# Carrying the last routed pair's scatter from the middle stage into the FFN stage, with double-buffered slot indices and the split gate/up buffers placed in `wp_h`

A Trainium2 kernel in raw Bass, reviewed for correctness before it was run.

## The reference

~~~python
import numpy as np
import jax
import jax.numpy as jnp
def _softmax(x, axis=-1):
    return jax.nn.softmax(x, axis=axis)
def _gelu(x):
    return jax.nn.gelu(x, approximate=True)
def _silu(x):
    return jax.nn.silu(x)
def _sigmoid(x):
    return jax.nn.sigmoid(x)
def _layernorm(x, axis=-1, eps=1e-05):
    m = jnp.mean(x, axis=axis, keepdims=True)
    v = jnp.var(x, axis=axis, keepdims=True)
    return (x - m) / jnp.sqrt(v + eps)
def _scatter_add(tgt, idx, src, axis=0):
    return tgt.at[idx].add(src)
def _segment_sum(src, seg, n):
    return jax.ops.segment_sum(src, seg, n)
kernel_name = 'mk_adaln_d1_jaxref_r4_9e13ce'
def setup_inputs(seed: int=0):
    np.random.seed(seed)
    _w = jnp.asarray
    def _L0_attn_setup():
        import jax, jax.numpy as jnp
        import numpy as np
        B, SQ, H = (2, 512, 512)
        NH = 16
        HN = H // NH
        key = jax.random.key(seed)
        ks = jax.random.split(key, 6)
        query = jax.random.normal(ks[0], (B, SQ, H), dtype=jnp.float32)
        k_in = jax.random.normal(ks[1], (B, SQ, H), dtype=jnp.float32)
        v_in = jax.random.normal(ks[2], (B, SQ, H), dtype=jnp.float32)
        Wqkv = jax.random.normal(ks[3], (3 * H, H), dtype=jnp.float32) * (1.0 / np.sqrt(H))
        Wproj = jax.random.normal(ks[4], (H, H), dtype=jnp.float32) * (1.0 / np.sqrt(H))
        bproj = jnp.zeros((H,), dtype=jnp.float32)
        return {'query': query, 'key': k_in, 'value': v_in, 'Wqkv': Wqkv, 'Wproj': Wproj, 'bproj': bproj}
    _L0_attn_in = _L0_attn_setup()
    def _L0_ffn_setup():
        import jax, jax.numpy as jnp
        import numpy as np
        B, S, H = (1, 256, 512)
        E, K = (32, 4)
        F, FS = (352, 1408)
        CAP = 64
        def silu(x):
            return x * jax.nn.sigmoid(x)
        key = jax.random.key(seed)
        ks = jax.random.split(key, 9)
        sc = 0.02
        return {'hidden_states': jax.random.normal(ks[0], (B, S, H), jnp.float32), 'Wr': jax.random.normal(ks[1], (H, E), jnp.float32) * sc, 'Wg': jax.random.normal(ks[2], (E, H, F), jnp.float32) * sc, 'Wu': jax.random.normal(ks[3], (E, H, F), jnp.float32) * sc, 'Wd': jax.random.normal(ks[4], (E, F, H), jnp.float32) * sc, 'Wsg': jax.random.normal(ks[5], (H, FS), jnp.float32) * sc, 'Wsu': jax.random.normal(ks[6], (H, FS), jnp.float32) * sc, 'Wsd': jax.random.normal(ks[7], (FS, H), jnp.float32) * sc, 'Wse': jax.random.normal(ks[8], (H, 1), jnp.float32) * sc}
    _L0_ffn_in = _L0_ffn_setup()
    _L0_c = _w((lambda *s: np.random.randn(*s).astype(np.float32) * 0.05)(2, 512))
    _L0_wmod = _w((lambda *s: np.random.randn(*s).astype(np.float32) * 0.05)(512, 6 * 512) * 512 ** (-0.5))
    _d = {'L0_attn_query': _L0_attn_in['query'], 'L0_attn_key': _L0_attn_in['key'], 'L0_attn_value': _L0_attn_in['value'], 'L0_attn_Wqkv': _L0_attn_in['Wqkv'], 'L0_attn_Wproj': _L0_attn_in['Wproj'], 'L0_attn_bproj': _L0_attn_in['bproj'], 'L0_ffn_Wr': _L0_ffn_in['Wr'], 'L0_ffn_Wg': _L0_ffn_in['Wg'], 'L0_ffn_Wu': _L0_ffn_in['Wu'], 'L0_ffn_Wd': _L0_ffn_in['Wd'], 'L0_ffn_Wsg': _L0_ffn_in['Wsg'], 'L0_ffn_Wsu': _L0_ffn_in['Wsu'], 'L0_ffn_Wsd': _L0_ffn_in['Wsd'], 'L0_ffn_Wse': _L0_ffn_in['Wse'], 'L0_c': _L0_c, 'L0_wmod': _L0_wmod}
    _x0 = _d['L0_attn_query']
    _d['L0_attn_query'] = jax.random.normal(jax.random.fold_in(jax.random.key(seed), 1), (2, 1024, 512), dtype=_x0.dtype)
    del _x0
    return _d
def reference(L0_attn_query, L0_attn_key, L0_attn_value, L0_attn_Wqkv, L0_attn_Wproj, L0_attn_bproj, L0_ffn_Wr, L0_ffn_Wg, L0_ffn_Wu, L0_ffn_Wd, L0_ffn_Wsg, L0_ffn_Wsu, L0_ffn_Wsd, L0_ffn_Wse, L0_c, L0_wmod):
    def _L0_attn_ref(query, key, value, Wqkv, Wproj, bproj):
        import jax, jax.numpy as jnp
        import numpy as np
        B, SQ, H = (2, 512, 512)
        NH = 16
        HN = H // NH
        b, sq, h = query.shape
        nh, hn = (NH, HN)
        norm = 1.0 / jnp.sqrt(jnp.asarray(hn, query.dtype))
        x = jnp.transpose(query, (1, 0, 2)).reshape(sq * b, h)
        mixed = x @ Wqkv.T
        mixed = mixed.reshape(sq, b, nh, 3, hn)
        q = mixed[..., 0, :]
        k = mixed[..., 1, :]
        v = mixed[..., 2, :]
        q = q.reshape(sq, b * nh, hn).transpose(1, 0, 2)
        k = k.reshape(sq, b * nh, hn).transpose(1, 0, 2)
        v = v.reshape(sq, b * nh, hn).transpose(1, 0, 2)
        attn = jnp.einsum('gqd,gkd->gqk', q, k) * norm
        attn = jax.nn.softmax(attn, axis=-1)
        ctx = jnp.einsum('gqk,gkd->gqd', attn, v)
        ctx = ctx.reshape(nh, b, sq, hn)
        ctx = jnp.transpose(ctx, (2, 1, 0, 3)).reshape(sq * b, h)
        out = ctx @ Wproj.T + bproj
        out = out.reshape(sq, b, h)
        return jnp.transpose(out, (1, 0, 2))
    def _L0_ffn_ref(hidden_states, Wr, Wg, Wu, Wd, Wsg, Wsu, Wsd, Wse):
        import jax, jax.numpy as jnp
        import numpy as np
        B, S, H = (1, 256, 512)
        E, K = (32, 4)
        F, FS = (352, 1408)
        CAP = 64
        def silu(x):
            return x * jax.nn.sigmoid(x)
        b, s_len, h = hidden_states.shape
        x = hidden_states.reshape(-1, h)
        T = x.shape[0]
        probs = jax.nn.softmax(x @ Wr, axis=-1)
        topw, topi = jax.lax.top_k(probs, K)
        topw = topw / jnp.sum(topw, axis=-1, keepdims=True)
        shared = silu(x @ Wsg) * (x @ Wsu) @ Wsd
        shared = shared * jax.nn.sigmoid(x @ Wse)
        sel = topi.reshape(-1)
        w = topw.reshape(-1)
        tok = jnp.repeat(jnp.arange(T), K)
        oh = jax.nn.one_hot(sel, E, dtype=jnp.int32)
        pos = (jnp.cumsum(oh, axis=0) * oh).sum(-1) - 1
        valid = (pos < CAP).astype(x.dtype)
        posc = jnp.clip(pos, 0, CAP - 1)
        xe = jnp.zeros((E, CAP, h), x.dtype).at[sel, posc].add(x[tok] * valid[:, None])
        g = silu(jnp.einsum('ech,ehf->ecf', xe, Wg))
        u = jnp.einsum('ech,ehf->ecf', xe, Wu)
        ye = jnp.einsum('ecf,efh->ech', g * u, Wd)
        y_pair = ye[sel, posc] * (w * valid)[:, None]
        out = shared.at[tok].add(y_pair)
        return out.reshape(b, s_len, h)
    x = L0_attn_query
    mod = (_silu(L0_c) @ L0_wmod).reshape(L0_c.shape[0], 6, 1, -1)
    sa, ca, ga, sb, cb, gb = (mod[:, 0], mod[:, 1], mod[:, 2], mod[:, 3], mod[:, 4], mod[:, 5])
    ga = (2 * (ga >= 0) - 1) * jnp.maximum(jnp.abs(ga), 0.25)
    gb = (2 * (gb >= 0) - 1) * jnp.maximum(jnp.abs(gb), 0.25)
    h = _layernorm(x, axis=-1) * (1 + ca) + sa
    x = x + ga * _L0_attn_ref(h, L0_attn_key, L0_attn_value, L0_attn_Wqkv, L0_attn_Wproj, L0_attn_bproj)
    h = _layernorm(x, axis=-1) * (1 + cb) + sb
    x = x + gb * _L0_ffn_ref(h, L0_ffn_Wr, L0_ffn_Wg, L0_ffn_Wu, L0_ffn_Wd, L0_ffn_Wsg, L0_ffn_Wsu, L0_ffn_Wsd, L0_ffn_Wse)
    return x
_drawn_inputs = setup_inputs
def setup_inputs(seed=0):
    import zlib
    import numpy as np
    out = dict(_drawn_inputs(seed))
    spreads = {'L0_attn_bproj': (0.0, 0.334)}
    factors = {'L0_attn_Wqkv': 3.368,
     'L0_attn_Wproj': 3.365,
     'L0_ffn_Wr': 8.0,
     'L0_ffn_Wg': 8.0,
     'L0_ffn_Wu': 8.0,
     'L0_ffn_Wd': 8.0,
     'L0_ffn_Wsg': 5.541,
     'L0_ffn_Wsu': 5.421,
     'L0_ffn_Wsd': 5.42,
     'L0_ffn_Wse': 8.0}
    for name, (base, spread) in spreads.items():
        noise = np.random.default_rng([zlib.crc32(name.encode()), seed]).standard_normal(out[name].shape)
        drawn = base * np.exp(spread * noise) if base else spread * noise
        out[name] = jnp.asarray(drawn.astype(out[name].dtype))
    for name, factor in factors.items():
        out[name] = (out[name] * factor).astype(out[name].dtype)
    return out
~~~

## The kernel before

This version passed the check below.

Parts that the change does not touch are left out, as marked.

~~~python
from contextlib import ExitStack
import concourse.bass as bass
from concourse import mybir
ALU = mybir.AluOpType
ACT = mybir.ActivationFunctionType
AX = mybir.AxisListType
F32 = mybir.dt.float32
F32R = mybir.dt.float32r
BF16 = mybir.dt.bfloat16
U32 = mybir.dt.uint32
I32 = mybir.dt.int32
P = 128
B, S, D = 2, 1024, 512
T = B * S
KT = D // P
NH, HN = 16, 32
PAIRS = B * NH // 2
HALF = 512
TT = T // P
E, TOPK, F, CAP = 32, 4, 352, 64
FS = 1408
FT = FS // P
CH = T // HALF
SLOTS = E * CAP
EPS = 1e-5
F_TILES = [(0, 128), (128, 128), (256, 96)]
PAIR_BYTES = 4
# ... lines 28 to 31 left out
def hold(eng, passed, sem, value):
    ge(eng, sem, value)
    if not isinstance(value, int):
        eng.sem_inc(passed, 1)
def adaln_kernel(nc, x, wqk, wv, wproj, bproj, wr_se, c, wmod, wsh, wgu, wd_a, wd_b, out):
    mod_rows = nc.dram_tensor("mod_rows", (4, B, D), F32).ap()
    gb_rows = nc.dram_tensor("gb_rows", (CH, D), F32).ap()
    inv_d = nc.dram_tensor("inv_d", (2, 2, S), F32).ap()
    ctx_t = nc.dram_tensor("ctx_t", (D, B, S), F32).ap()
    x1_d = nc.dram_tensor("x1_d", (T, D), F32).ap()
    res_d = nc.dram_tensor("res_d", (T, D), F32).ap()
    xe_d = nc.dram_tensor("xe_d", (SLOTS, D), F32).ap()
    ye_d = nc.dram_tensor("ye_d", (SLOTS, D), F32).ap()
    with ExitStack() as top:
        ident = top.enter_context(nc.sbuf_tensor("ident", [P, P], F32))
        wp_h = top.enter_context(nc.sbuf_tensor("wp_h", [P, KT, D], F32R))
        wp_l = top.enter_context(nc.sbuf_tensor("wp_l", [P, KT, D], F32R))
        prologue_and_attention(nc, x, wqk, wv, wproj, c, wmod, mod_rows, gb_rows, inv_d, ctx_t, xe_d,
                               ident, wp_h, wp_l)
        slots = top.enter_context(nc.sbuf_tensor("slots", [P, TT, TOPK], U32))
        wtop = top.enter_context(nc.sbuf_tensor("wtop", [P, TT, TOPK], F32))
        gbt = top.enter_context(nc.sbuf_tensor("gbt", [P, B, D], F32))
        with ExitStack() as mid:
            sgate = mid.enter_context(nc.sbuf_tensor("sgate", [P, TT], F32))
            h2h = mid.enter_context(nc.sbuf_tensor("h2h", [P, KT, T], F32R))
            h2l = mid.enter_context(nc.sbuf_tensor("h2l", [P, KT, T], F32R))
            first = {
                "w_raw": mid.enter_context(nc.sbuf_tensor("ws_raw", [P, 3, 3 * D], F32)),
                "e_gu": mid.enter_context(nc.sbuf_tensor("e_gu", [P, 2, 2, KT, F], F32)),
                "e_da": mid.enter_context(nc.sbuf_tensor("e_da", [P, 2, 2, D], F32)),
                "e_db": mid.enter_context(nc.sbuf_tensor("e_db", [F - 2 * P, 2, D], F32)),
                "s_wl": [mid.enter_context(nc.semaphore(f"ws_loaded{n}")) for n in range(3)],
                "s_lgu": mid.enter_context(nc.semaphore("expert_gate_up_loaded")),
                "s_ld": mid.enter_context(nc.semaphore("expert_down_loaded")),
            }
            middle(nc, x, wp_h, wp_l, bproj, wr_se, mod_rows, ctx_t, x1_d, xe_d,
                   ident, slots, wtop, gbt, sgate, h2h, h2l, wsh, wgu, wd_a, wd_b, first)
            ffn(nc, first, wsh, wgu, wd_a, wd_b, x1_d, res_d, xe_d, ye_d, gb_rows, ident, sgate, h2h, h2l,
                slots, wtop, gbt, out)
def prologue_and_attention(nc, x, wqk, wv, wproj, c, wmod, mod_rows, gb_rows, inv_d, ctx_t, xe_d,
                           ident, wp_h, wp_l):
    with ExitStack() as ctx:
        def sb(name, shape, dt=F32):
            return ctx.enter_context(nc.sbuf_tensor(name, shape, dt))
        hth = sb("hth", [P, KT, T], F32R)
        htl = sb("htl", [P, KT, T], F32R)
        v_all = sb("v_all", [P, TT, D])
        wqk_h = sb("wqk_h", [P, KT, P], F32R)
        wqk_l = sb("wqk_l", [P, KT, P], F32R)
        prologue(nc, x, wqk, wv, wproj, c, wmod, mod_rows, gb_rows, xe_d, ident, hth, htl, v_all,
                 wqk_h, wqk_l, wp_h, wp_l)
        attention(nc, wqk, inv_d, ctx_t, ident, hth, htl, v_all, wqk_h, wqk_l)
def prologue(nc, x, wqk, wv, wproj, c, wmod, mod_rows, gb_rows, xe_d, ident, hth, htl, v_all,
             wqk_h, wqk_l, wp_h, wp_l):
    GROUPS = T // HALF
    with ExitStack() as ctx:
        def sb(name, shape, dt=F32):
            return ctx.enter_context(nc.sbuf_tensor(name, shape, dt))
        def sem(name):
            return ctx.enter_context(nc.semaphore(name))
# ... lines 92 to 112 left out
        banks = [ctx.enter_context(nc.psum_tensor(f"pro_bank{n}", [P, HALF], F32)) for n in range(8)]
        ps_rest, ps_first, ps_modt, ps_v, ps_t = banks[0], banks[1], banks[2:4], banks[1:4], banks[4:8]
        NV = len(ps_v)
# ... lines 116 to 148 left out
        def _(eng):
# ... lines 150 to 174 left out
            for n in range(SLOTS // P):
                eng.dma_start(xe_d[n * P:(n + 1) * P, :], zero[:]).then_inc(s_xe, 16)
            hold(eng, passed, s_rowst, 16 * (4 + CH // B))
            hold(eng, passed, s_xe, 16 * (SLOTS // P))
        @block.gpsimd
        def _(eng):
            eng.memset(ident[:], 0.0).then_inc(s_id, 1)
            eng.memset(zero[:], 0.0).then_inc(s_zero, 1)
            eng.wait_ge(s_id, 1)
# ... lines 184 to 278 left out
        def _(eng):
            eng.wait_ge(s_e, 1)
            eng.tensor_scalar(c_e[:], c_e[:], 1.0, None, ALU.add).then_inc(s_silu, 1)
            eng.wait_ge(s_silu, 1)
            eng.reciprocal(c_e[:], c_e[:]).then_inc(s_silu, 1)
            eng.wait_ge(s_silu, 2)
            eng.tensor_tensor(c_silu[:], c_sb[:], c_e[:], ALU.mult).then_inc(s_silu, 1)
            def layer_norm(g):
                ge(eng, s_xh, 4 * g)
                for n in range(4):
# ... lines 289 to 292 left out
                    eng.wait_ge(s_stat, 9 * g + 2 * n + 2)
                eng.tensor_scalar(veps[:], mv[:, :, 1], EPS, None, ALU.add).then_inc(s_stat, 1)
                eng.wait_ge(s_rstd, g + 1)
                for n in range(4):
# ... lines 297 to 328 left out
            eng.tensor_scalar(mod_t[:, 1].rearrange("p k b -> p (k b)"), ps_modt[1][:, 0:KT * B],
                              1.0, None, ALU.add).then_inc(s_modc, 1)
            for g in range(GROUPS):
                if g + 1 < GROUPS:
# ... lines 333 to 345 left out
def attention(nc, wqk, inv_d, ctx_t, ident, hth, htl, v_all, wqk_h, wqk_l):
    NI = PAIRS // 2
    SCALE = float(HN) ** -0.5
    QT = S // P
    CC = S // HALF
    STACK = 3 * HN
    UNITS = [(hd, qt) for qt in range(QT) for hd in range(2)]
    PER_STEP = [0, 0, 2, 3, 3, 3, 3, 2]
    MOVES, MOVES_H = 7, 5
    with ExitStack() as ctx:
        def sb(name, shape, dt=F32):
            return ctx.enter_context(nc.sbuf_tensor(name, shape, dt))
        def sem(name):
            return ctx.enter_context(nc.semaphore(name))
# ... lines 360 to 373 left out
        ps_s = [ctx.enter_context(nc.psum_tensor(f"ps_s{n}", [P, HALF], F32)) for n in range(2)]
        ps_t = [ctx.enter_context(nc.psum_tensor(f"ps_t{n}", [P, S], F32)) for n in range(2)]
        ps_o = ctx.enter_context(nc.psum_tensor("ps_o", [P, S], F32))
# ... lines 377 to 404 left out
        def each_pair(eng, body):
# ... lines 406 to 410 left out
            for i in range(NI - 2, NI):
                for r in range(2):
                    body(i, r)
        def exists(i):
            return not isinstance(i, int) or i < NI
        def move_part(eng, part, r, j, n, done):
# ... lines 417 to 521 left out
        def _(eng):
# ... lines 523 to 539 left out
            def score(u, r, m):
# ... lines 541 to 552 left out
                eng.matmul(ps_s[cc][:], stack[0:STACK, r, hd, qt * P:(qt + 1) * P],
                           stack[0:STACK, r, 2 + hd, cc * HALF:(cc + 1) * HALF],
                           start=True, stop=True).then_inc(s_sc, 1)
            def max_rows(u):
                ge(eng, s_mch, 3 * (u + 1))
# ... lines 558 to 645 left out
        def _(eng):
# ... lines 647 to 683 left out
            def body(i, r):
                u = 2 * i + r
                if exists(i + 1):
                    low_part(u + 2)
                if exists(i + r):
                    maxima(u + 1)
                else:
                    inverse(u - 1)
                ge(eng, s_pv, QT * (u + 1))
                ge(eng, s_cn, 2 * u)
                if exists(i + r):
                    eng.tensor_copy(o_sb[:], ps_o[:]).then_inc(s_oc, 1)
            each_pair(eng, body)
            ge(eng, s_cst, 32 * (PAIRS - 1))
            for cc in range(CC):
                cols = slice(cc * HALF, (cc + 1) * HALF)
                eng.reciprocal(rsum[:, cols], ps_o[:, cols]).then_inc(s_rs, 1)
                ge(eng, s_rs, PAIRS + cc)
                for hd in range(2):
                    q = 64 * hd
                    mul = eng.tensor_tensor(cnorm[q:q + HN, cols], ps_o[q:q + HN, cols],
                                            rsum[q + HN:q + 2 * HN, cols], ALU.mult)
                    if cc == CC - 1:
                        mul.then_inc(s_cn, 1)
def middle(nc, x, wp_h, wp_l, bproj, wr_se, mod_rows, ctx_t, x1_d, xe_d,
           ident, slots, wtop, gbt, sgate, h2h, h2l, wsh, wgu, wd_a, wd_b, first):
    PR = TT // 2
    with ExitStack() as ctx:
        def sb(name, shape, dt=F32):
            return ctx.enter_context(nc.sbuf_tensor(name, shape, dt))
        def sem(name):
            return ctx.enter_context(nc.semaphore(name))
        bp_raw = sb("bp_raw", [1, D])
        bp_h = sb("bp_h", [1, D], F32R)
# ... lines 718 to 722 left out
        sb_t = sb("sb_t", [P, B, D])
        iota_e = sb("iota_e", [P, 2, TOPK, E])
        slot_a = sb("slot_a", [P, 2, E])
        slot_b = sb("slot_b", [P, 2, E])
        lower = sb("lower", [P, P], BF16)
        ones = sb("ones", [P, P], BF16)
        seen = sb("seen", [P, E], BF16)
        ct = sb("ct", [P, 2, KT, P])
        ct_h = sb("ct_h", [P, 2, KT, P], F32R)
        ct_l = sb("ct_l", [P, 2, KT, P], F32R)
        xt = sb("xt", [P, 2, D])
        x1 = sb("x1", [P, 2, D])
        xhat = sb("xhat2", [P, 2, D])
        h2 = sb("h2", [P, 2, 2, D])
        h2t = sb("h2t", [P, 2, KT, P])
        stats = sb("stats2", [P, 2, 6])
        mv = sb("mv2", [P, 2, 2])
        veps = sb("veps2", [P, 2])
        rstd = sb("rstd2", [P, 2])
        mhalf = sb("mhalf2", [P, 2])
        nmax = sb("nmax2", [P, 2])
        esum = sb("esum", [P, 2])
        ex = sb("ex", [P, 2, E])
        ese = sb("ese", [P, 2])
        prb = sb("prb", [P, 2, E])
        top8 = sb("top8", [P, 2, 8])
        idx8 = sb("idx8", [P, 2, 8], U32)
        idxf = sb("idxf", [P, 2, TOPK])
        onehot = sb("onehot", [P, 2, TOPK, E])
        mask = sb("mask", [P, 2, E], BF16)
        wsum = sb("wsum", [P, 2])
        wnorm = sb("wnorm", [P, 2, TOPK])
        over = sb("over", [P, 2, E])
        slotv = sb("slotv", [P, 2, E])
        pick = sb("pick", [P, 2, TOPK, E])
        slotf = sb("slotf", [P, 2, TOPK])
        slot_i = sb("slot_i", [P, 2, TOPK], U32)
        ps_y = [ctx.enter_context(nc.psum_tensor(f"ps_y{n}", [P, D], F32)) for n in range(2)]
        ps_h = [ctx.enter_context(nc.psum_tensor(f"ps_h{n}", [P, D], F32)) for n in range(2)]
        ps_r = ctx.enter_context(nc.psum_tensor("ps_r", [P, 2, D // 2], F32))
        ps_p = ctx.enter_context(nc.psum_tensor("ps_p", [P, 2, D // 2], F32))
        s_tb = sem("first_tables_loaded")
        s_tb1 = sem("second_tables_loaded")
        s_bps = sem("bproj_split")
        s_tab = sem("tables_ready")
        s_cst = sem("mid_constants")
# ... lines 769 to 782 left out
        s_h2h = sem("h2h_ready")
        s_h2l = sem("h2l_ready")
        s_lg = sem("logits_ready")
        s_nm = sem("nmax_ready")
        s_ex = sem("router_exp")
        s_rt = sem("routing_step")
        s_mk = sem("mask_ready")
        s_pos = sem("positions_ready")
        s_sl = sem("slots_ready")
        s_sc = [sem("scattered0"), sem("scattered1")]
        x_t = x.rearrange("b s d -> (b s) d")
        ctx_v = ctx_t.rearrange("(k p) b s -> p k (b s)", p=P)
        def at(n, size):
            return slice(n, n + size) if isinstance(n, int) else bass.ds(n, size)
        def table(a, b):
            return a[:, b] if isinstance(b, int) else a[:, bass.ds(b, 1), :].rearrange("p o d -> p (o d)")
        def each_pair(eng, body):
            for i in range(2):
                body(i, i, 0)
            with eng.Fori(1, PR // 2 - 1) as j:
                body(2 * j, 0, j - 1)
                body(2 * j + 1, 1, 1)
            for i in range(PR - 2, PR):
                body(i, i % 2, 1)
        def exists(i):
            return not isinstance(i, int) or i < PR
        passed = sem("waits_passed")
        block = ctx.enter_context(nc.Block())
        @block.sync
        def _(eng):
# ... lines 813 to 819 left out
            def store_x1(i, r):
                hold(eng, passed, s_x1, 2 * i + (r + 1))
                eng.dma_start(x1_d[at((2 * i + r) * P, P), :], x1[:, r]).then_inc(s_x1s[r], 16)
            def load_tables(b):
                for src, dst in ((mod_rows[0], ga_t), (mod_rows[2], cb_t), (mod_rows[1], sb_t)):
# ... lines 825 to 836 left out
            def body(i, q, b):
                if exists(i + 2):
                    load_ct(i + 2)
                if exists(i + 1):
                    for r in range(2):
                        store_x1(i + 1, r)
                        if exists(i + 2):
                            load_xt(i + 2, r)
                if isinstance(i, int) and i == 0:
                    load_tables(1)
                    for b in range(B):
                        eng.dma_start(gbt[:, b], mod_rows[3][b:b + 1, :].to_broadcast([P, D]))\
                            .then_inc(s_tb1, 16)
                    eng.dma_start(first["w_raw"][:, 0], wsh[0]).then_inc(first["s_wl"][0], 16)
                if isinstance(i, int) and i == 1:
                    eng.dma_start(first["w_raw"][:, 1], wsh[1]).then_inc(first["s_wl"][1], 16)
                    eng.dma_start(first["e_gu"][:].rearrange("p a b k f -> p (a b k f)"), wgu[0])\
                        .then_inc(first["s_lgu"], 16)
                    eng.dma_start(first["e_da"][:].rearrange("p a b n -> p (a b n)"), wd_a[0])\
                        .then_inc(first["s_ld"], 16)
                    eng.dma_start(first["e_db"][:].rearrange("p a n -> p (a n)"), wd_b[0])\
                        .then_inc(first["s_ld"], 16)
            each_pair(eng, body)
            for r in range(2):
                eng.wait_ge(s_x1s[r], 16 * PR)
            eng.wait_ge(s_tb1, 16 * (3 + B))
        @block.gpsimd
        def _(eng):
# ... lines 865 to 869 left out
            eng.affine_select(out=lower[:], in_=lower[:], compare_op=ALU.is_gt, fill=0.0, base=0,
                              pattern=[[1, P]], channel_multiplier=-1).then_inc(s_cst, 1)
            eng.iota(iota_e[:], pattern=[[0, 2], [0, TOPK], [1, E]], base=0, channel_multiplier=0,
                     allow_small_or_imprecise_dtypes=True).then_inc(s_cst, 1)
            eng.iota(slot_a[:], pattern=[[0, 2], [CAP, E]], base=0, channel_multiplier=0,
                     allow_small_or_imprecise_dtypes=True).then_inc(s_cst, 1)
            eng.iota(slot_b[:], pattern=[[0, 2], [T - CAP, E]], base=2 * SLOTS, channel_multiplier=0,
                     allow_small_or_imprecise_dtypes=True).then_inc(s_cst, 1)
            eng.wait_ge(s_cst, 8)
            eng.wait_ge(s_tb, 16 * 5)
            eng.tensor_scalar(cb_t[:, 0], cb_t[:, 0], 1.0, None, ALU.add).then_inc(s_tab, 1)
            def rsqrt(i):
                hold(eng, passed, s_st, 5 * (i + 1))
                eng.tensor_tensor(rstd[:], veps[:], mhalf[:], ALU.pow).then_inc(s_rstd, 1)
            def send(i, q, r):
                hold(eng, passed, s_sl, i + 1)
                for k in range(TOPK):
                    eng.indirect_dma_start(
                        out=xe_d, out_offset=bass.IndirectOffsetOnAxis(ap=slot_i[:, r, k:k + 1], axis=0),
                        in_=h2[:, q, r], in_offset=None, bounds_check=SLOTS - 1, oob_is_err=False)\
                        .then_inc(s_sc[r], 16)
            rsqrt(0)
            def body(i, q, b):
                if exists(i + 1):
                    rsqrt(i + 1)
                if not (isinstance(i, int) and i == 0):
                    send(i - 1, 1 - q, 1)
                send(i, q, 0)
                if isinstance(i, int) and i == 0:
                    eng.wait_ge(s_tb1, 16 * (3 + B))
                    eng.tensor_scalar(cb_t[:, 1], cb_t[:, 1], 1.0, None, ALU.add).then_inc(s_tab, 1)
            each_pair(eng, body)
            send(PR - 1, (PR - 1) % 2, 1)
            for r in range(2):
                eng.wait_ge(s_sc[r], 16 * TOPK * PR)
        @block.tensor
        def _(eng):
            def project(i, r):
                ge(eng, s_ctl, 2 * i + (r + 1))
                ge(eng, s_x1a, 2 * i + (r - 1))
                for k in range(KT):
                    for m, (a, w) in enumerate(((ct_h, wp_h), (ct_h, wp_l), (ct_l, wp_h))):
                        eng.matmul(ps_y[r][:], a[:, r, k, :], w[:, k, :],
                                   start=(k == 0 and m == 0), stop=False)
                eng.matmul(ps_y[r][:], one_row[:], bp_h[:], start=False, stop=False)
                eng.matmul(ps_y[r][:], one_row[:], bp_l[:], start=False, stop=True).then_inc(s_py, 1)
            def transposes(i, q):
                for r in range(2):
                    ge(eng, s_h2, 2 * i + (r + 1))
                    ge(eng, s_h2h, 2 * i + (r - 1))
                    for k in range(KT):
                        tr = eng.transpose(ps_h[r][:, k * P:(k + 1) * P], h2[:, q, r, k * P:(k + 1) * P],
                                           ident[:])
                    tr.then_inc(s_tr, 1)
            def logits(i):
# ... lines 925 to 931 left out
            def positions(i):
                ge(eng, s_mk, 3 * i + 1)
                ge(eng, s_sl, i)
                eng.matmul(ps_p[:, 0, 0:E], lower[:], mask[:, 0], start=True, stop=False)
                eng.matmul(ps_p[:, 0, 0:E], ones[:], seen[:], start=False, stop=True)
                eng.matmul(ps_p[:, 1, 0:E], lower[:], mask[:, 1], start=True, stop=False)
                eng.matmul(ps_p[:, 1, 0:E], ones[:], mask[:, 0], start=False, stop=False)
                eng.matmul(ps_p[:, 1, 0:E], ones[:], seen[:], start=False, stop=True).then_inc(s_pos, 1)
            eng.wait_ge(s_bps, 3)
            for i in range(2):
# ... lines 942 to 991 left out
        def _(eng):
            STEPS = 14
# ... lines 994 to 999 left out
            def residual(i, b):
# ... lines 1001 to 1016 left out
                ge(eng, s_rstd, i)
                eng.tensor_scalar(veps[:], mv[:, :, 1], EPS, None, ALU.add).then_inc(s_st, 1)
            def modulate(i, q, b):
                for r in range(2):
# ... lines 1021 to 1025 left out
                for r in range(2):
                    ge(eng, s_xh, 2 * i + (r + 1))
                    if not (isinstance(i, int) and i < 2):
                        ge(eng, s_tr, 2 * i - 2)
                        ge(eng, s_sc[r], (16 * TOPK) * i - 16 * TOPK)
                    eng.scalar_tensor_tensor(out=h2[:, q, r], in0=xhat[:, r], scalar=rstd[:, r:r + 1],
                                             in1=table(sb_t, b), op0=ALU.mult, op1=ALU.add)\
                        .then_inc(s_h2, 1)
            def router_max(i):
                ge(eng, s_lg, i + 1)
                ge(eng, s_ex, 3 * i)
                eng.tensor_reduce(nmax[:], ps_r[:, :, 0:E], AX.X, ALU.max, negate=True).then_inc(s_nm, 1)
            def low(i):
                for r in range(2):
                    ge(eng, s_h2h, 2 * i + (r + 1))
                    cols = at((2 * i + r) * P, P)
                    eng.tensor_tensor(h2l[:, :, cols], h2t[:, r], h2h[:, :, cols].bitcast(F32),
                                      ALU.subtract).then_inc(s_h2l, 1)
            def route(i):
                def step(n, ins):
                    ins.then_inc(s_rt, 1)
                def after(n, alone=False):
                    if alone:
                        hold(eng, passed, s_rt, STEPS * i + n)
                    else:
                        ge(eng, s_rt, STEPS * i + n)
                ge(eng, s_ex, 3 * i + 3)
                step(1, eng.reciprocal(esum[:], esum[:]))
                step(2, eng.tensor_scalar(ese[:], ese[:], 1.0, None, ALU.add))
                after(1)
                step(3, eng.tensor_tensor(prb[:], ex[:], esum[:].unsqueeze(2).to_broadcast([P, 2, E]),
# ... lines 1057 to 1064 left out
                step(5, mxi)
                eng.reciprocal(sgate[:, at(2 * i, 2)], ese[:])
                after(5)
                step(6, eng.tensor_copy(idxf[:], idx8[:, :, 0:TOPK]))
                eng.tensor_reduce(wsum[:], top8[:, :, 0:TOPK], AX.X, ALU.add)
                after(6)
                step(7, eng.tensor_tensor(onehot[:], iota_e[:],
                                          idxf[:].unsqueeze(3).to_broadcast([P, 2, TOPK, E]), ALU.is_equal))
                after(7)
                with nc.allow_low_precision(reason="sums of a one and three zeros are exact"):
# ... lines 1075 to 1077 left out
                after(8)
                step(9, eng.tensor_tensor(wnorm[:], top8[:, :, 0:TOPK],
                                          wsum[:].unsqueeze(2).to_broadcast([P, 2, TOPK]), ALU.mult))
                ge(eng, s_pos, i + 1)
                eng.tensor_tensor(seen[:], seen[:], mask[:, 0], ALU.add).then_inc(s_mk, 1)
# ... lines 1083 to 1089 left out
                after(11)
                step(12, eng.tensor_tensor(pick[:], onehot[:],
                                           slotv[:].unsqueeze(2).to_broadcast([P, 2, TOPK, E]), ALU.mult))
                after(12)
                step(13, eng.tensor_reduce(slotf[:], pick[:], AX.X, ALU.add))
                after(13)
                step(14, eng.scalar_tensor_tensor(out=wtop[:, at(2 * i, 2), :], in0=slotf[:],
                                                  scalar=float(SLOTS), in1=wnorm[:],
                                                  op0=ALU.is_lt, op1=ALU.mult))
                for r in range(2):
                    ge(eng, s_sc[r], 16 * TOPK * i)
                eng.tensor_copy(slots[:, at(2 * i, 2), :], slotf[:])
                eng.tensor_copy(slot_i[:], slotf[:]).then_inc(s_sl, 1)
            eng.memset(one_row[:].bitcast(F32), 1.0).then_inc(s_bps, 1)
            low_ct(0)
            eng.wait_ge(s_tb, 16 * 5)
            eng.tensor_copy(bp_h[:], bp_raw[:]).then_inc(s_bps, 1)
            eng.wait_ge(s_bps, 2)
            eng.tensor_tensor(bp_l[:], bp_raw[:], bp_h[:].bitcast(F32), ALU.subtract).then_inc(s_bps, 1)
            residual(0, 0)
            low_ct(1)
            eng.wait_ge(s_tab, 1)
            modulate(0, 0, 0)
            eng.wait_ge(s_cst, 8)
            def body(i, q, b):
                if exists(i + 1):
                    residual(i + 1, b)
                if exists(i + 2):
                    low_ct(i + 2)
                router_max(i)
                low(i)
                route(i)
                if exists(i + 1):
                    modulate(i + 1, 1 - q, b)
                if isinstance(i, int) and i == 1:
                    eng.wait_ge(s_tab, 2)
            each_pair(eng, body)
def ffn(nc, first, wsh, wgu, wd_a, wd_b, x1_d, res_d, xe_d, ye_d, gb_rows, ident, sgate, h2h, h2l,
        slots, wtop, gbt, out):
    QC = HALF // P
    FIRST_POINTS = (0, 4, 7, 11, 14, 18)
    LATER_POINTS = (2, 6, 10, 14, 18)
    SLOT_USES = [len(range(s, FT, 3)) for s in range(3)]
    COMBINE = [(TT * (j + 1)) // FT - (TT * j) // FT for j in range(FT)]
    def expert_pair(c, q):
        return q if isinstance(c, int) and c == 0 else len(LATER_POINTS) * c + (
            len(FIRST_POINTS) - len(LATER_POINTS) + q)
    def at_point(c, last, p):
        starts = () if last else FIRST_POINTS if isinstance(c, int) and c == 0 else LATER_POINTS
        return [(expert_pair(c, q), p - p0, q, len(starts)) for q, p0 in enumerate(starts)
                if 0 <= p - p0 < 4]
    def before(n, j):
        return n - 3 if j >= 3 else n - (j + 1 + (FT - 1 - j) % 3)
    with ExitStack() as ctx:
        def sb(name, shape, dt=F32):
            return ctx.enter_context(nc.sbuf_tensor(name, shape, dt))
        def sem(name):
            return ctx.enter_context(nc.semaphore(name))
        def psum(name):
            return ctx.enter_context(nc.psum_tensor(name, [P, HALF], F32))
        w_raw, e_gu, e_da, e_db = (first[n] for n in ("w_raw", "e_gu", "e_da", "e_db"))
        w_h = sb("ws_h", [P, 3, 3 * D], F32R)
        w_l = sb("ws_l", [P, 3, 3 * D], F32R)
        sil = sb("sil", [P, HALF])
        gu = sb("gu", [P, HALF])
        gu_h = sb("gu_h", [P, 2, HALF], F32R)
        gu_l = sb("gu_l", [P, 2, HALF], F32R)
        res = sb("res", [P, QC, D])
        tmp = sb("tmp", [P, D])
        gbc = sb("gbc", [P, D])
        e_x = sb("e_x", [P, D])
        e_xt = sb("e_xt", [P, KT, P])
        e_sil = sb("e_sil", [P, F])
        e_h = sb("e_h", [P, F])
        e_ht = sb("e_ht", [P, 3, P])
        e_y = sb("e_y", [P, D])
        free = e_gu[:].rearrange("p a b k f -> p (a b k f)")
        got = [[free[:, (TOPK * g + k) * D:(TOPK * g + k + 1) * D] for k in range(TOPK)] for g in range(2)]
        rest = [free[:, (2 * TOPK + g) * D:(2 * TOPK + g + 1) * D] for g in range(2)]
        total = [e_x, e_y]
        acc = [psum(f"ps_acc{n}") for n in range(QC)]
        ps_g, ps_u, ps_m0, ps_m1 = psum("ps_gate"), psum("ps_up"), psum("ps_m0"), psum("ps_m1")
        s_wl, s_lgu, s_ld = first["s_wl"], first["s_lgu"], first["s_ld"]
        s_wh = sem("ws_high")
        s_ws = sem("ws_split")
# ... lines 1175 to 1205 left out
        REST = TT - QC
        def each_chunk(eng, body):
            body(0, False)
            with eng.Fori(1, CH - 1) as c:
                body(c, False)
            body(CH - 1, True)
        def rows(at, n):
            return slice(at, at + n) if isinstance(at, int) else bass.ds(at, n)
        def at(a, i):
            return a[i] if isinstance(i, int) else a[bass.ds(i, 1)].rearrange("o p n -> (o p) n")
        passed = sem("waits_passed")
        block = ctx.enter_context(nc.Block())
        @block.sync
        def _(eng):
            def load_shared(n, j):
                hold(eng, passed, s_ws, before(n, j) + 1)
                eng.dma_start(w_raw[:, j % 3], wsh[j]).then_inc(s_wl[j % 3], 16)
            def load_gu(e):
                hold(eng, passed, s_e1, e)
                eng.dma_start(e_gu[:].rearrange("p a b k f -> p (a b k f)"), at(wgu, e)).then_inc(s_lgu, 16)
            def load_x(e):
                hold(eng, passed, s_e0, e)
                eng.dma_start(e_x[:], xe_d[rows(e * P, P), :]).then_inc(s_lx, 16)
            def load_down(e):
                hold(eng, passed, s_e3, e)
                eng.dma_start(e_da[:].rearrange("p a b n -> p (a b n)"), at(wd_a, e)).then_inc(s_ld, 16)
                eng.dma_start(e_db[:].rearrange("p a n -> p (a n)"), at(wd_b, e)).then_inc(s_ld, 16)
            def store_y(e):
                hold(eng, passed, s_ey, e + 1)
                eng.dma_start(ye_d[rows(e * P, P), :], e_y[:]).then_inc(s_yst, 16)
            load_x(0)
            def store_res(c):
                hold(eng, passed, s_res, QC * (c + 1))
                for q in range(QC):
                    eng.dma_start(res_d[rows(c * HALF + q * P, P), :], res[:, q]).then_inc(s_rst, 16)
            def load_rest(t):
                ge(eng, s_tot, t - 1)
                eng.dma_start(rest[t % 2], res_d[rows(t * P, P), :]).then_inc(s_rest[t % 2], 16)
            def body(c, last):
                first = isinstance(c, int) and c == 0
                load_shared(FT * c + 2, 2)
                if not (first or last):
                    e = expert_pair(c, 0)
                    load_x(e)
                    load_gu(e)
                    load_down(e)
                if not first:
                    store_res(c - 1)
                hold(eng, passed, s_rst, 16 * QC * c)
                for q in range(QC):
                    eng.dma_start(res[:, q], x1_d[rows(c * HALF + q * P, P), :]).then_inc(s_x1, 16)
                hold(eng, passed, s_tmp, QC * c)
                src = gb_rows[rows(c, 1), :]
                eng.dma_start(gbc[:], src.to_broadcast([P, D])).then_inc(s_gb, 16)
                t = 0
# ... lines 1261 to 1264 left out
                for j in range(FT):
                    n = FT * c + j
                    if j >= 1 and not (last and j + 2 >= FT):
                        load_shared(n + 2, (j + 2) % FT)
                    for point in (2 * j, 2 * j + 1):
# ... lines 1270 to 1287 left out
            each_chunk(eng, body)
            for q in range(QC):
                eng.wait_ge(s_res, QC * (CH - 1) + q + 1)
                eng.dma_start(out_t[rows((REST + q) * P, P), :], res[:, q]).then_inc(s_fin, 16)
            for g in range(2):
                eng.wait_ge(s_out[g], 16 * (REST // 2))
            eng.wait_ge(s_fin, 16 * QC)
        @block.gpsimd
        def _(eng):
            eng.wait_ge(s_e1, E // 2)
            eng.memset(free[:, 0:2 * TOPK * D], 0.0).then_inc(s_zero, 1)
            eng.wait_ge(s_zero, 1)
            eng.wait_ge(s_yst, 16 * E // 2)
            for t in range(TT):
                ge(eng, s_tot, t - 1)
                for k in range(TOPK):
                    eng.indirect_dma_start(
                        out=got[t % 2][k], out_offset=None, in_=ye_d,
                        in_offset=bass.IndirectOffsetOnAxis(ap=slots[:, t, k:k + 1], axis=0),
                        bounds_check=SLOTS - 1, oob_is_err=False).then_inc(s_got[t % 2], 16)
        @block.tensor
        def _(eng):
            def gate_up(c, n, j):
                ge(eng, s_ws, n + 1)
                for part, (bank, done, free) in enumerate(((ps_g, s_g, s_sil), (ps_u, s_u, s_gu))):
                    ge(eng, free, n)
                    for k in range(KT):
                        col = part * D + k * P
                        for m, (w, h) in enumerate(((w_h, h2h), (w_l, h2h), (w_h, h2l))):
                            mm = eng.matmul(bank[:], w[:, j % 3, col:col + P],
                                            h[:, k, rows(c * HALF, HALF)],
                                            start=(k == 0 and m == 0), stop=(k == KT - 1 and m == 2))
                    mm.then_inc(done, 1)
            def down(c, n, j):
# ... lines 1322 to 1325 left out
                for q in range(QC):
                    for m, (g, w) in enumerate(((gu_h, w_h), (gu_h, w_l), (gu_l, w_h))):
                        mm = eng.matmul(acc[q][:], g[:, j % 2, q * P:(q + 1) * P],
                                        w[:, j % 3, 2 * D:3 * D],
# ... lines 1330 to 1376 left out
        def _(eng):
# ... lines 1378 to 1382 left out
            def body(c, last):
# ... lines 1384 to 1400 left out
                for j in range(FT):
# ... lines 1402 to 1409 left out
                    ge(eng, s_dn, n if j == 0 else n - 1)
                    eng.activation(gu_h[:, j % 2], gu[:], ACT.Copy).then_inc(s_guh, 1)
                    if j == FT - 1 and not last:
                        split(n + 1, 0, SLOT_USES[0] * c + (SLOT_USES[0] + 1))
# ... lines 1414 to 1416 left out
        def _(eng):
# ... lines 1418 to 1421 left out
            def combine(t):
                g, q = t % 2, t - REST
                STEPS = 5
# ... lines 1425 to 1492 left out
def kernel(L0_attn_query, L0_attn_key, L0_attn_value, L0_attn_Wqkv, L0_attn_Wproj, L0_attn_bproj,
# ... lines 1494 to 1525 left out
    for name, a in arrays.items():
        a = np.ascontiguousarray(a)
        given[f"in_{name}"] = a
        aps[name] = nc.dram_tensor(f"in_{name}", a.shape, mybir.dt.from_np(a.dtype), kind="ExternalInput").ap()
    aps["out"] = nc.dram_tensor("out_0", (B, S, D), F32, kind="ExternalOutput").ap()
# ... lines 1531 to 1534 left out
~~~

## The change

The change takes the last MoE scatter off the exit path of `middle`. `h2`, the slot indices and the scatter semaphores move to the scope shared with `ffn`, so pair 7's rows are sent at the start of `ffn` and its sync queue waits for all scatters before the first expert load. `slot_i` gets a second buffer indexed by pair parity, so routing a pair no longer waits for the previous pair's scatter. `gu_h` and `gu_l` reuse the dead `wp_h` to pay for the SBUF that `h2` now holds, and the early FFN weight loads move to pair `PR - 2`.

~~~diff
--- before.py
+++ after.py
@@ -59,15 +59,18 @@
                 "w_raw": mid.enter_context(nc.sbuf_tensor("ws_raw", [P, 3, 3 * D], F32)),
                 "e_gu": mid.enter_context(nc.sbuf_tensor("e_gu", [P, 2, 2, KT, F], F32)),
                 "e_da": mid.enter_context(nc.sbuf_tensor("e_da", [P, 2, 2, D], F32)),
                 "e_db": mid.enter_context(nc.sbuf_tensor("e_db", [F - 2 * P, 2, D], F32)),
+                "h2": mid.enter_context(nc.sbuf_tensor("h2", [P, 2, 2, D], F32)),
+                "slot_i": mid.enter_context(nc.sbuf_tensor("slot_i", [P, 2, 2, TOPK], U32)),
+                "s_sc": [mid.enter_context(nc.semaphore(f"scattered{n}")) for n in range(2)],
                 "s_wl": [mid.enter_context(nc.semaphore(f"ws_loaded{n}")) for n in range(3)],
                 "s_lgu": mid.enter_context(nc.semaphore("expert_gate_up_loaded")),
                 "s_ld": mid.enter_context(nc.semaphore("expert_down_loaded")),
             }
             middle(nc, x, wp_h, wp_l, bproj, wr_se, mod_rows, ctx_t, x1_d, xe_d,
                    ident, slots, wtop, gbt, sgate, h2h, h2l, wsh, wgu, wd_a, wd_b, first)
-            ffn(nc, first, wsh, wgu, wd_a, wd_b, x1_d, res_d, xe_d, ye_d, gb_rows, ident, sgate, h2h, h2l,
+            ffn(nc, first, wp_h, wsh, wgu, wd_a, wd_b, x1_d, res_d, xe_d, ye_d, gb_rows, ident, sgate, h2h, h2l,
                 slots, wtop, gbt, out)
 def prologue_and_attention(nc, x, wqk, wv, wproj, c, wmod, mod_rows, gb_rows, inv_d, ctx_t, xe_d,
                            ident, wp_h, wp_l):
     with ExitStack() as ctx:
@@ -704,8 +707,13 @@
                     mul = eng.tensor_tensor(cnorm[q:q + HN, cols], ps_o[q:q + HN, cols],
                                             rsum[q + HN:q + 2 * HN, cols], ALU.mult)
                     if cc == CC - 1:
                         mul.then_inc(s_cn, 1)
+def send_rows(eng, xe_d, first, q, r):
+    for k in range(TOPK):
+        index = bass.IndirectOffsetOnAxis(ap=first["slot_i"][:, q, r, k:k + 1], axis=0)
+        eng.indirect_dma_start(out=xe_d, out_offset=index, in_=first["h2"][:, q, r], in_offset=None,
+                               bounds_check=SLOTS - 1, oob_is_err=False).then_inc(first["s_sc"][r], 16)
 def middle(nc, x, wp_h, wp_l, bproj, wr_se, mod_rows, ctx_t, x1_d, xe_d,
            ident, slots, wtop, gbt, sgate, h2h, h2l, wsh, wgu, wd_a, wd_b, first):
     PR = TT // 2
     with ExitStack() as ctx:
@@ -732,9 +740,9 @@
         ct_l = sb("ct_l", [P, 2, KT, P], F32R)
         xt = sb("xt", [P, 2, D])
         x1 = sb("x1", [P, 2, D])
         xhat = sb("xhat2", [P, 2, D])
-        h2 = sb("h2", [P, 2, 2, D])
+        h2, slot_i = first["h2"], first["slot_i"]
         h2t = sb("h2t", [P, 2, KT, P])
         stats = sb("stats2", [P, 2, 6])
         mv = sb("mv2", [P, 2, 2])
         veps = sb("veps2", [P, 2])
@@ -755,9 +763,8 @@
         over = sb("over", [P, 2, E])
         slotv = sb("slotv", [P, 2, E])
         pick = sb("pick", [P, 2, TOPK, E])
         slotf = sb("slotf", [P, 2, TOPK])
-        slot_i = sb("slot_i", [P, 2, TOPK], U32)
         ps_y = [ctx.enter_context(nc.psum_tensor(f"ps_y{n}", [P, D], F32)) for n in range(2)]
         ps_h = [ctx.enter_context(nc.psum_tensor(f"ps_h{n}", [P, D], F32)) for n in range(2)]
         ps_r = ctx.enter_context(nc.psum_tensor("ps_r", [P, 2, D // 2], F32))
         ps_p = ctx.enter_context(nc.psum_tensor("ps_p", [P, 2, D // 2], F32))
@@ -788,9 +795,9 @@
         s_rt = sem("routing_step")
         s_mk = sem("mask_ready")
         s_pos = sem("positions_ready")
         s_sl = sem("slots_ready")
-        s_sc = [sem("scattered0"), sem("scattered1")]
+        s_sc = first["s_sc"]
         x_t = x.rearrange("b s d -> (b s) d")
         ctx_v = ctx_t.rearrange("(k p) b s -> p k (b s)", p=P)
         def at(n, size):
             return slice(n, n + size) if isinstance(n, int) else bass.ds(n, size)
@@ -847,9 +854,9 @@
                     for b in range(B):
                         eng.dma_start(gbt[:, b], mod_rows[3][b:b + 1, :].to_broadcast([P, D]))\
                             .then_inc(s_tb1, 16)
                     eng.dma_start(first["w_raw"][:, 0], wsh[0]).then_inc(first["s_wl"][0], 16)
-                if isinstance(i, int) and i == 1:
+                if isinstance(i, int) and i == PR - 2:
                     eng.dma_start(first["w_raw"][:, 1], wsh[1]).then_inc(first["s_wl"][1], 16)
                     eng.dma_start(first["e_gu"][:].rearrange("p a b k f -> p (a b k f)"), wgu[0])\
                         .then_inc(first["s_lgu"], 16)
                     eng.dma_start(first["e_da"][:].rearrange("p a b n -> p (a b n)"), wd_a[0])\
@@ -882,27 +889,21 @@
                 hold(eng, passed, s_st, 5 * (i + 1))
                 eng.tensor_tensor(rstd[:], veps[:], mhalf[:], ALU.pow).then_inc(s_rstd, 1)
             def send(i, q, r):
                 hold(eng, passed, s_sl, i + 1)
-                for k in range(TOPK):
-                    eng.indirect_dma_start(
-                        out=xe_d, out_offset=bass.IndirectOffsetOnAxis(ap=slot_i[:, r, k:k + 1], axis=0),
-                        in_=h2[:, q, r], in_offset=None, bounds_check=SLOTS - 1, oob_is_err=False)\
-                        .then_inc(s_sc[r], 16)
+                send_rows(eng, xe_d, first, q, r)
             rsqrt(0)
             def body(i, q, b):
                 if exists(i + 1):
                     rsqrt(i + 1)
                 if not (isinstance(i, int) and i == 0):
                     send(i - 1, 1 - q, 1)
-                send(i, q, 0)
+                if exists(i + 1):
+                    send(i, q, 0)
                 if isinstance(i, int) and i == 0:
                     eng.wait_ge(s_tb1, 16 * (3 + B))
                     eng.tensor_scalar(cb_t[:, 1], cb_t[:, 1], 1.0, None, ALU.add).then_inc(s_tab, 1)
             each_pair(eng, body)
-            send(PR - 1, (PR - 1) % 2, 1)
-            for r in range(2):
-                eng.wait_ge(s_sc[r], 16 * TOPK * PR)
         @block.tensor
         def _(eng):
             def project(i, r):
                 ge(eng, s_ctl, 2 * i + (r + 1))
@@ -1040,9 +1041,9 @@
                     ge(eng, s_h2h, 2 * i + (r + 1))
                     cols = at((2 * i + r) * P, P)
                     eng.tensor_tensor(h2l[:, :, cols], h2t[:, r], h2h[:, :, cols].bitcast(F32),
                                       ALU.subtract).then_inc(s_h2l, 1)
-            def route(i):
+            def route(i, q):
                 def step(n, ins):
                     ins.then_inc(s_rt, 1)
                 def after(n, alone=False):
                     if alone:
@@ -1095,12 +1096,13 @@
                 after(13)
                 step(14, eng.scalar_tensor_tensor(out=wtop[:, at(2 * i, 2), :], in0=slotf[:],
                                                   scalar=float(SLOTS), in1=wnorm[:],
                                                   op0=ALU.is_lt, op1=ALU.mult))
-                for r in range(2):
-                    ge(eng, s_sc[r], 16 * TOPK * i)
+                if not (isinstance(i, int) and i < 2):
+                    for r in range(2):
+                        ge(eng, s_sc[r], (16 * TOPK) * i - 16 * TOPK)
                 eng.tensor_copy(slots[:, at(2 * i, 2), :], slotf[:])
-                eng.tensor_copy(slot_i[:], slotf[:]).then_inc(s_sl, 1)
+                eng.tensor_copy(slot_i[:, q], slotf[:]).then_inc(s_sl, 1)
             eng.memset(one_row[:].bitcast(F32), 1.0).then_inc(s_bps, 1)
             low_ct(0)
             eng.wait_ge(s_tb, 16 * 5)
             eng.tensor_copy(bp_h[:], bp_raw[:]).then_inc(s_bps, 1)
@@ -1117,15 +1119,15 @@
                 if exists(i + 2):
                     low_ct(i + 2)
                 router_max(i)
                 low(i)
-                route(i)
+                route(i, q)
                 if exists(i + 1):
                     modulate(i + 1, 1 - q, b)
                 if isinstance(i, int) and i == 1:
                     eng.wait_ge(s_tab, 2)
             each_pair(eng, body)
-def ffn(nc, first, wsh, wgu, wd_a, wd_b, x1_d, res_d, xe_d, ye_d, gb_rows, ident, sgate, h2h, h2l,
+def ffn(nc, first, wp_h, wsh, wgu, wd_a, wd_b, x1_d, res_d, xe_d, ye_d, gb_rows, ident, sgate, h2h, h2l,
         slots, wtop, gbt, out):
     QC = HALF // P
     FIRST_POINTS = (0, 4, 7, 11, 14, 18)
     LATER_POINTS = (2, 6, 10, 14, 18)
@@ -1151,10 +1153,9 @@
         w_h = sb("ws_h", [P, 3, 3 * D], F32R)
         w_l = sb("ws_l", [P, 3, 3 * D], F32R)
         sil = sb("sil", [P, HALF])
         gu = sb("gu", [P, HALF])
-        gu_h = sb("gu_h", [P, 2, HALF], F32R)
-        gu_l = sb("gu_l", [P, 2, HALF], F32R)
+        gu_h, gu_l = wp_h[:, 0:2], wp_h[:, 2:4]
         res = sb("res", [P, QC, D])
         tmp = sb("tmp", [P, D])
         gbc = sb("gbc", [P, D])
         e_x = sb("e_x", [P, D])
@@ -1232,8 +1233,10 @@
                 eng.dma_start(e_db[:].rearrange("p a n -> p (a n)"), at(wd_b, e)).then_inc(s_ld, 16)
             def store_y(e):
                 hold(eng, passed, s_ey, e + 1)
                 eng.dma_start(ye_d[rows(e * P, P), :], e_y[:]).then_inc(s_yst, 16)
+            for r in range(2):
+                eng.wait_ge(first["s_sc"][r], 16 * TOPK * TT // 2)
             load_x(0)
             def store_res(c):
                 hold(eng, passed, s_res, QC * (c + 1))
                 for q in range(QC):
@@ -1293,8 +1296,10 @@
                 eng.wait_ge(s_out[g], 16 * (REST // 2))
             eng.wait_ge(s_fin, 16 * QC)
         @block.gpsimd
         def _(eng):
+            for r in range(2):
+                send_rows(eng, xe_d, first, 1, r)
             eng.wait_ge(s_e1, E // 2)
             eng.memset(free[:, 0:2 * TOPK * D], 0.0).then_inc(s_zero, 1)
             eng.wait_ge(s_zero, 1)
             eng.wait_ge(s_yst, 16 * E // 2)
~~~

## The check

The check is the build for the chip, then a run in the instruction-level simulator with its race detector on. The run must end, and the outputs must be finite and agree with the reference within bounds. The ways it can end:

A. it passes
B. a data race: two accesses to the same memory (SBUF, PSUM or DRAM) that nothing orders, a PSUM bank conflict among them
C. a semaphore race: a wait that different increments can meet, or an increment or clear that is not ordered with a wait and can change what the wait sees
D. deadlock or hang: instructions wait on each other for ever, whether the build finds the cycle, the simulator stops, or the run times out
E. NaN or inf turns up in an output or on the way
F. wrong values: finite, but they differ from the reference by more than the check allows
G. a read of memory that was never written or still holds another tile's data, or an access out of bounds
H. the build refuses the kernel: no space, an operand or instruction that the hardware rules do not allow, or a check of the builder such as low-precision accumulation
I. the chip stops the program with an error

## The review, before the run

**Scatter totals.** Here TT = 16, PR = 8, TOPK = 4, so each `(i, r)` send adds 64 to `s_sc[r]`. In `middle`, r = 0 is sent for i = 0..6, because `if exists(i + 1)` drops i = 7. r = 1 is sent for i = 0..6 through `send(i - 1, 1 - q, 1)`. `ffn` sends `(7, q=1)` for both r. Each semaphore ends at 512, which equals `16 * TOPK * TT // 2`. `load_x(0)` follows that wait, so `xe_d` is complete before it is read.

**Buffers across the block boundary.** Pair 7 uses `h2[:, 1]` (written by `modulate(7, 1)`) and `slot_i[:, 1]` (written by `route(7, 1)`). Both live in `mid`, and `ffn` does not write them. Safe.

**Reuse of `slot_i[:, q]` and `h2[:, q, r]` (least trust).** Both rely on `ge(eng, s_sc[r], (16 * TOPK) * i - 16 * TOPK)`, meaning sends 0..i-2 are finished. That holds only if send i-1 cannot have added to the same semaphore before sends 0..i-2 are known complete.

The old `route(i)` waited for `16 * TOPK * i` before it raised `s_sl`. Send i was therefore issued only after every earlier send was known complete, and the later wait in `modulate` was already met. The new `route` waits for one pair less, and not at all for i < 2.

Trace r = 0:
- `send(0,0,0)` issues once `s_sl >= 1`.
- Vector runs `route(1)` with no scatter wait and raises `s_sl` to 2.
- GpSimd may now issue `send(1,1,0)`, also on `s_sc[0]`. Its queue never waits on `s_sc`. The preceding `rsqrt(2)` depends on `residual(2)`, which does not know about the scatter either.
- Vector reaches `modulate(2)` and waits `s_sc[0] >= 64` before overwriting `h2[:, 0, 0]`.

Up to 128 increments can be in flight, and any 64 of them meet the wait. The Trainium skill's page "DMA: Bandwidth & Descriptors" says DMAs sharing a semaphore can fill each other's count because up to 16 engines finish independently, and that one queue does not order completions. The wait therefore does not prove that `send(0,0,0)` has finished reading `h2[:, 0, 0]`.

The same holds for each later pair: `modulate(i+1)` waits 64·i while sends i-1 and i can both be outstanding. `route(i)` repeats a count already accepted there, so it adds no protection.

For r = 1 most trips are closed. `send(i, ., 1)` sits behind `rsqrt(i + 2)`, which needs `residual(i + 2)`, issued after the `modulate(i + 1)` wait. The tail is open: GpSimd body 7 has no `rsqrt(8)`, so `send(6,0,1)` can overlap the wait of 384 in `modulate(7)`.

The rest of the kernel avoids this shape with `s_got[t % 2]`, `s_wl[j % 3]` and separate `s_tb`/`s_tb1`. `s_sc` is split by r, while the buffers now alternate by q. In simulated time the scatters may finish well within a pair, but no line of code orders them.

**`gu_h`/`gu_l` in `wp_h`.** `wp_h` is `[P, 4, 512]` F32R, so each half is `[P, 2, 512]`, the old shape and dtype. Its last use is `project` in `middle`. Safe.

**SBUF.** The tensors shown for `ffn` add to 212,352 bytes per partition, 64 more than before, against about 212,992 usable. Tight, but it fits unless omitted lines hold more.

**Moved loads.** `i == PR - 2` is emitted once as an integer trip after the loop, so the counts on `s_wl[1]`, `s_lgu` and `s_ld` are unchanged. Safe.

**Names and shapes.** The local `first` in `ffn`'s sync `body` shadows the dictionary only inside `body`, which does not use it. `slot_i[:, q, r, k:k + 1]` is `[P, 1]`. Safe.

**Deadlock.** Every new wait is weaker than the old one or covers sends that are always issued. None seen.

**Numerics.** Arithmetic is unchanged. With scatters finishing in order in the simulator, values would be right.

Chances: A 0.17, B 0.10, C 0.66, D 0.02, E 0.01, F 0.01, G 0.01, H 0.02, I 0.00.

Forecast: C

## The result

The version failed with a semaphore race.

~~~text
SemaphoreRace: DVE (I-5898) waits for semaphore $160 scattered0 >= 64, which can be met by Pool (I-4923) (incremented it to 16), Pool (I-4926) (incremented it to 32), Pool (I-4929) (incremented it to 48), Pool (I-4932) (incremented it to 64) and also by Pool (I-4953) (incremented it to 80), Pool (I-4956) (incremented it to 96), Pool (I-4959) (incremented it to 112), Pool (I-4962) (incremented it to 128): on hardware the wait may pass after either.
~~~

## The repair

A later version passed the same check. Against the failing version:

~~~diff
--- before.py
+++ after.py
@@ -56,19 +56,20 @@
             h2h = mid.enter_context(nc.sbuf_tensor("h2h", [P, KT, T], F32R))
             h2l = mid.enter_context(nc.sbuf_tensor("h2l", [P, KT, T], F32R))
             first = {
                 "w_raw": mid.enter_context(nc.sbuf_tensor("ws_raw", [P, 3, 3 * D], F32)),
                 "e_gu": mid.enter_context(nc.sbuf_tensor("e_gu", [P, 2, 2, KT, F], F32)),
                 "e_da": mid.enter_context(nc.sbuf_tensor("e_da", [P, 2, 2, D], F32)),
                 "e_db": mid.enter_context(nc.sbuf_tensor("e_db", [F - 2 * P, 2, D], F32)),
                 "h2": mid.enter_context(nc.sbuf_tensor("h2", [P, 2, 2, D], F32)),
                 "slot_i": mid.enter_context(nc.sbuf_tensor("slot_i", [P, 2, 2, TOPK], U32)),
-                "s_sc": [mid.enter_context(nc.semaphore(f"scattered{n}")) for n in range(2)],
+                "s_sc": [[mid.enter_context(nc.semaphore(f"scattered{q}{r}")) for r in range(2)]
+                         for q in range(2)],
                 "s_wl": [mid.enter_context(nc.semaphore(f"ws_loaded{n}")) for n in range(3)],
                 "s_lgu": mid.enter_context(nc.semaphore("expert_gate_up_loaded")),
                 "s_ld": mid.enter_context(nc.semaphore("expert_down_loaded")),
             }
             middle(nc, x, wp_h, wp_l, bproj, wr_se, mod_rows, ctx_t, x1_d, xe_d,
                    ident, slots, wtop, gbt, sgate, h2h, h2l, wsh, wgu, wd_a, wd_b, first)
             ffn(nc, first, wp_h, wsh, wgu, wd_a, wd_b, x1_d, res_d, xe_d, ye_d, gb_rows, ident, sgate, h2h, h2l,
                 slots, wtop, gbt, out)
 def prologue_and_attention(nc, x, wqk, wv, wproj, c, wmod, mod_rows, gb_rows, inv_d, ctx_t, xe_d,
@@ -706,19 +707,19 @@
                     q = 64 * hd
                     mul = eng.tensor_tensor(cnorm[q:q + HN, cols], ps_o[q:q + HN, cols],
                                             rsum[q + HN:q + 2 * HN, cols], ALU.mult)
                     if cc == CC - 1:
                         mul.then_inc(s_cn, 1)
 def send_rows(eng, xe_d, first, q, r):
     for k in range(TOPK):
         index = bass.IndirectOffsetOnAxis(ap=first["slot_i"][:, q, r, k:k + 1], axis=0)
         eng.indirect_dma_start(out=xe_d, out_offset=index, in_=first["h2"][:, q, r], in_offset=None,
-                               bounds_check=SLOTS - 1, oob_is_err=False).then_inc(first["s_sc"][r], 16)
+                               bounds_check=SLOTS - 1, oob_is_err=False).then_inc(first["s_sc"][q][r], 16)
 def middle(nc, x, wp_h, wp_l, bproj, wr_se, mod_rows, ctx_t, x1_d, xe_d,
            ident, slots, wtop, gbt, sgate, h2h, h2l, wsh, wgu, wd_a, wd_b, first):
     PR = TT // 2
     with ExitStack() as ctx:
         def sb(name, shape, dt=F32):
             return ctx.enter_context(nc.sbuf_tensor(name, shape, dt))
         def sem(name):
             return ctx.enter_context(nc.semaphore(name))
         bp_raw = sb("bp_raw", [1, D])
@@ -1022,19 +1023,19 @@
                     ge(eng, s_h2, 2 * i)
                     eng.scalar_tensor_tensor(out=xhat[:, r], in0=x1[:, r], scalar=mv[:, r, 0:1],
                                              in1=table(cb_t, b), op0=ALU.subtract, op1=ALU.mult)\
                         .then_inc(s_xh, 1)
                 ge(eng, s_rstd, i + 1)
                 for r in range(2):
                     ge(eng, s_xh, 2 * i + (r + 1))
                     if not (isinstance(i, int) and i < 2):
                         ge(eng, s_tr, 2 * i - 2)
-                        ge(eng, s_sc[r], (16 * TOPK) * i - 16 * TOPK)
+                        ge(eng, s_sc[q][r], (8 * TOPK) * i - 8 * TOPK * q)
                     eng.scalar_tensor_tensor(out=h2[:, q, r], in0=xhat[:, r], scalar=rstd[:, r:r + 1],
                                              in1=table(sb_t, b), op0=ALU.mult, op1=ALU.add)\
                         .then_inc(s_h2, 1)
             def router_max(i):
                 ge(eng, s_lg, i + 1)
                 ge(eng, s_ex, 3 * i)
                 eng.tensor_reduce(nmax[:], ps_r[:, :, 0:E], AX.X, ALU.max, negate=True).then_inc(s_nm, 1)
             def low(i):
                 for r in range(2):
@@ -1093,19 +1094,19 @@
                                            slotv[:].unsqueeze(2).to_broadcast([P, 2, TOPK, E]), ALU.mult))
                 after(12)
                 step(13, eng.tensor_reduce(slotf[:], pick[:], AX.X, ALU.add))
                 after(13)
                 step(14, eng.scalar_tensor_tensor(out=wtop[:, at(2 * i, 2), :], in0=slotf[:],
                                                   scalar=float(SLOTS), in1=wnorm[:],
                                                   op0=ALU.is_lt, op1=ALU.mult))
                 if not (isinstance(i, int) and i < 2):
                     for r in range(2):
-                        ge(eng, s_sc[r], (16 * TOPK) * i - 16 * TOPK)
+                        ge(eng, s_sc[q][r], (8 * TOPK) * i - 8 * TOPK * q)
                 eng.tensor_copy(slots[:, at(2 * i, 2), :], slotf[:])
                 eng.tensor_copy(slot_i[:, q], slotf[:]).then_inc(s_sl, 1)
             eng.memset(one_row[:].bitcast(F32), 1.0).then_inc(s_bps, 1)
             low_ct(0)
             eng.wait_ge(s_tb, 16 * 5)
             eng.tensor_copy(bp_h[:], bp_raw[:]).then_inc(s_bps, 1)
             eng.wait_ge(s_bps, 2)
             eng.tensor_tensor(bp_l[:], bp_raw[:], bp_h[:].bitcast(F32), ALU.subtract).then_inc(s_bps, 1)
             residual(0, 0)
@@ -1229,19 +1230,20 @@
                 eng.dma_start(e_x[:], xe_d[rows(e * P, P), :]).then_inc(s_lx, 16)
             def load_down(e):
                 hold(eng, passed, s_e3, e)
                 eng.dma_start(e_da[:].rearrange("p a b n -> p (a b n)"), at(wd_a, e)).then_inc(s_ld, 16)
                 eng.dma_start(e_db[:].rearrange("p a n -> p (a n)"), at(wd_b, e)).then_inc(s_ld, 16)
             def store_y(e):
                 hold(eng, passed, s_ey, e + 1)
                 eng.dma_start(ye_d[rows(e * P, P), :], e_y[:]).then_inc(s_yst, 16)
             for r in range(2):
-                eng.wait_ge(first["s_sc"][r], 16 * TOPK * TT // 2)
+                for q in range(2):
+                    eng.wait_ge(first["s_sc"][q][r], 16 * TOPK * TT // 4)
             load_x(0)
             def store_res(c):
                 hold(eng, passed, s_res, QC * (c + 1))
                 for q in range(QC):
                     eng.dma_start(res_d[rows(c * HALF + q * P, P), :], res[:, q]).then_inc(s_rst, 16)
             def load_rest(t):
                 ge(eng, s_tot, t - 1)
                 eng.dma_start(rest[t % 2], res_d[rows(t * P, P), :]).then_inc(s_rest[t % 2], 16)
             def body(c, last):
~~~

## Why

**The fault.** All r = 0 scatters add to one semaphore, `s_sc[0]` (`scattered0`), 64 per pair: four DMAs of 16 each. The wait in `modulate`, `ge(eng, s_sc[r], (16 * TOPK) * i - 16 * TOPK)`, is not touched by the change. The change removes what had kept it unambiguous.

Before, `route(i)` waited `ge(eng, s_sc[r], 16 * TOPK * i)` and only then raised `s_sl`. `send(i, ...)` holds on `s_sl >= i + 1`. So pair i's scatter could be issued only after all earlier ones were known complete. For pair 1 this meant `s_sc[0] >= 64` before `s_sl` became 2.

The new `route` skips the wait when `i < 2`, and afterwards waits for one pair less.

**The order of events:**
- `route(0)` raises `s_sl` to 1. GpSimd may issue `send(0, 0, 0)`, which takes `scattered0` to 16, 32, 48 and 64.
- In Vector body 1, `route(1)` raises `s_sl` to 2 with no scatter wait. GpSimd may issue `send(1, 1, 0)`, which takes it to 80, 96, 112 and 128.
- Vector then reaches `modulate(2, 0, ...)`, which waits for 2·64 − 64 = 64 before it overwrites `h2[:, 0, 0]`.

Nothing holds back the second group of four until that wait has passed. The message lists exactly these eight Pool increments. The first four on `scattered0` in code order belong to `send(0, 0, 0)` and the next four to `send(1, 1, 0)`.

`route(2)` computes the same value, 64. The message does not name the source line, but `modulate(2)` is the first such wait in code order.

By the same reasoning later pairs are exposed for r = 0. For r = 1 only the tail is exposed: `send(6, 0, 1)` against the wait for 384 in `modulate(7)`. The run reported only the first case.

**The repair.** Giving each buffer parity its own semaphores removes the fault: the nested `s_sc` list, `.then_inc(first["s_sc"][q][r], 16)` in `send_rows`, and the wait `(8 * TOPK) * i - 8 * TOPK * q` in `modulate`.

The new value is 32·(i − q), which is 64 times the number of earlier pairs of that parity: 64 for i = 2 and 3, 128 for i = 4 and 5, 192 for i = 6 and 7. The next increments on the same semaphore come from `send(i, ...)`. That send needs `route(i)`, which stands after the `modulate(i)` wait on Vector. At the wait, no increment beyond the target can exist.

This is a cure. The wait now identifies the scatter whose `h2` and `slot_i` halves are about to be rewritten, and adjacent pairs can still overlap.

The wait in `route` had to be rewritten for the new list, but it asks for a count that `modulate(i)` has already accepted for both r. The `ffn` wait splits its total: 512 per semaphore becomes 256, four pairs of 64 on each. The old 512 was the final total, so it was not ambiguous.

The `wp_h` reuse, the move to `PR - 2` and the sending of pair 7 from `ffn` are kept in the later version, which passed, and play no part in the message.

**Not settled.** The runs do not show whether a scatter was ever overtaken in simulated time, or whether the failing version's values were right.

## On a chip

It could do harm: Vector may overwrite `h2[:, 0, 0]` while a lagging DMA engine still reads pair 0's rows, which would put wrong rows into `xe_d`. This rests on the skill page "DMA: Bandwidth & Descriptors", which says that a DMA's engines finish independently and that DMAs in flight on one semaphore can fill each other's count. No chip run is shown, and how often it would happen is unknown.

## The review in hindsight

The review was right, and the semaphore, the count and the increments in the message fit the wait it traced. The deciding step was to compare the old and new `route` as a gate on `s_sl`: "Send i was therefore issued only after every earlier send was known complete". That showed how an unchanged wait lost its protection. The trace of pairs 0 and 1 then gave the numbers 64 and 128 that the message prints.

One step can be made more exact: the review cites the page as saying that "one queue does not order completions", which the page does say. For a buffer that is about to be overwritten, what matters is the end of the read. The same page says that on one engine's queue a later descriptor's completion does guarantee that earlier ones have finished reading. The hazard therefore comes from skew between the 16 engines, which the review also mentions. The forecast does not depend on this.

## What to carry to other kernels

When a wait is relaxed so that one more transfer can be in flight, list every other wait on that semaphore and ask whether the relaxed wait was what kept them unambiguous. A count does not identify a transfer if a later transfer on that semaphore can be issued before the earlier one is known complete and its increments can meet the wait in place of the earlier one's. One repair is to split the semaphores along the same index as the buffers: when a buffer alternates by pair parity and its transfers may overlap, a completion semaphore per parity lets each wait count the uses of that half alone. Check then that the next transfer from that half cannot be issued before the wait has passed.
